# A change to a kernel

A Trainium2 kernel in Tile for eight cores. Each change is traced through the code before it is run; then its result is given, and at the end why.

## The inputs

From the reference program:

~~~python
kernel_name = 'mk_xattn_ffn_d1_seqx_r4_beda4d'
~~~

The reference program's inputs, by name, type and shape, before any split over the cores:

~~~text
x: bfloat16 [4, 512, 512]
ctx_1024: bfloat16 [4, 512, 256]
fside_BxSx2_0: bfloat16 [4, 512, 2]
L0_xattn_Wq: bfloat16 [512, 512]
L0_xattn_Wkv: bfloat16 [256, 1024]
L0_xattn_Wout: bfloat16 [512, 512]
L0_xattn_bout: bfloat16 [512]
L0_ffn_w1: bfloat16 [2048, 512]
L0_ffn_w2: bfloat16 [512, 2048]
L0_ffn_gamma: bfloat16 [512]
~~~

## The kernel

This version passes the check below.

~~~python
import ml_dtypes
import numpy as np
import concourse.bass as bass
import concourse.tile as tile
from concourse import mybir
from concourse.libnrt import PhysicalAddress, get_dma_mask_from_physical
F32 = mybir.dt.float32
F16 = mybir.dt.float16
BF = mybir.dt.bfloat16
ALU = mybir.AluOpType
ACT = mybir.ActivationFunctionType
AX = mybir.AxisListType
ENG = mybir.EngineType
MAGIC = 12582912.0
GROUPS = [list(range(8))]
def input_shard_spec():
    b = ("core_a", "core_b")
    e = ("core_a", "core_b", "hbm")
    return {
        "x": (b, "hbm", None),
        "ctx_1024": (b, None, None),
        "fside_BxSx2_0": (b, None, None),
        "L0_ffn_w1": (e, None),
        "L0_ffn_w2": (None, e),
    }
def _consts():
    row = np.arange(128)
    dd = np.arange(16)
    freq = 10000.0 ** (-np.arange(4) / 4.0) / (2 * np.pi)
    fr = freq[(dd % 8) // 2]
    f32c = np.zeros((128, 80), np.float32)
    f32c[:, 56], f32c[:, 57] = 1e-5, 1e-11
    f32c[:, 0:16] = fr[None, :]
    f32c[:, 16:32] = 0.25
    f32c[:, 32:48] = np.where(dd % 2 == 0, 0.5, 0.0)[None, :]
    f32c[:, 48:56] = (row // 16)[:, None] == np.arange(8)[None, :]
    return np.eye(128).astype(ml_dtypes.bfloat16), f32c
def kernel(tc, ins, outs):
    nc = tc.nc
    x, ctx, pos = ins["x"], ins["ctx_1024"], ins["fside_BxSx2_0"]
    Wq, Wkv, Wout = ins["L0_xattn_Wq"], ins["L0_xattn_Wkv"], ins["L0_xattn_Wout"]
    bout, w1, w2, gamma = ins["L0_xattn_bout"], ins["L0_ffn_w1"], ins["L0_ffn_w2"], ins["L0_ffn_gamma"]
    out = outs[0]
    identc, f32c = _consts()
    identd = nc.inline_tensor(identc, name="identc")
    f32d = nc.inline_tensor(f32c, name="f32c")
    V, P, S, T = nc.vector, nc.gpsimd, nc.scalar, nc.tensor
    with (
        tc.tile_pool(name="sb", bufs=1) as sb,
        tc.tile_pool(name="wk", bufs=2) as wk,
        tc.psum_pool(name="psq", bufs=2) as psq,
        tc.psum_pool(name="psu", bufs=2) as psu,
        tc.psum_pool(name="psm", bufs=2) as psm,
        tc.manual_schedule(engines={ENG.PE, ENG.Activation, ENG.DVE, ENG.Pool, ENG.SP}),
    ):
        def sbt(shape, dt, name):
            return sb.tile(shape, dt, name=name)
        ident = sbt([128, 128], BF, "ident")
        ident16 = sbt([128, 128], F16, "ident16")
        cst = sbt([128, 80], F32, "cst")
        pos6 = sbt([128, 6, 2], BF, "pos6")
        xt = sbt([128, 2, 512], BF, "xt")
        ct = sbt([128, 4, 256], BF, "ct")
        wq = sbt([128, 4, 512], BF, "wq")
        wk_ = sbt([128, 2, 512], BF, "wk_")
        wv = sbt([128, 2, 512], BF, "wv")
        wo = sbt([128, 4, 512], BF, "wo")
        w1s = sbt([128, 2, 512], BF, "w1s")
        w2s = sbt([128, 4, 256], BF, "w2s")
        gam = sbt([128, 512], BF, "gam")
        bo = sbt([1, 512], BF, "bo")
        wkvv = Wkv.rearrange("(c p) f -> p c f", p=128)
        wqv = Wq.rearrange("(c p) f -> p c f", p=128)
        pid = S.partition_id()
        S.dma_start(out=pos6[:, 4:6, :], in_=pos[0, bass.ds((pid % 2) * 256, 256), :].rearrange("(p t) c -> p t c", t=2))
        D = nc.sync.dma_start
        D(out=xt[:], in_=x[0].rearrange("(p t) f -> p t f", t=2))
        D(out=pos6[:, 0:4, :], in_=pos[0].rearrange("(p t) c -> p t c", t=4))
        D(out=cst[:], in_=f32d[:, :])
        D(out=ct[:], in_=ctx[0].rearrange("(p t) f -> p t f", t=4))
        D(out=ident[:], in_=identd[:, :])
        D(out=wk_[:, :, 0:256], in_=wkvv[:, :, 0:256])
        D(out=wq[:, :, 0:256], in_=wqv[:, :, 0:256])
        D(out=wv[:], in_=wkvv[:, :, 512:1024])
        D(out=wk_[:, :, 256:512], in_=wkvv[:, :, 256:512])
        D(out=wq[:, :, 256:512], in_=wqv[:, :, 256:512])
        D(out=w1s[:], in_=w1.rearrange("(c p) f -> p c f", p=128))
        D(out=w2s[:], in_=w2.rearrange("(c p) f -> p c f", p=128))
        D(out=wo[:], in_=Wout.rearrange("(c p) f -> p c f", p=128))
        D(out=bo[:], in_=bout[:].unsqueeze(0))
        D(out=gam[:], in_=gamma[:].partition_broadcast(128))
        one = sbt([128, 1], F32, "one")
        junk = sbt([128, 512], BF, "junk")
        vaug = sbt([128, 4, 32, 18], BF, "vaug")
        onesf = sbt([128, 128], F32, "onesf")
        ones1 = sbt([1, 128], BF, "ones1")
        maskb = sbt([128, 8, 128], BF, "maskb")
        warm = sbt([128, 512], BF, "warm")
        V.memset(warm[:], 0.0)
        V.memset(one[:], 0.0)
        V.memset(vaug[:, :, :, 16], 1.0)
        V.memset(ones1[:], 1.0)
        V.memset(onesf[:], 1.0)
        S.activation(junk[:, 0:1], one[:], ACT.Sin)
        tab = sbt([128, 6, 2, 16], F32, "tab")
        turns = sbt([128, 6, 2, 16], F32, "turns")
        rnd = sbt([128, 192], F32, "rnd")
        fr = cst[:, 0:16].rearrange("p (c j) -> p c j", c=2).unsqueeze(1).to_broadcast([128, 6, 2, 8])
        st = sbt([128, 6], F32, "st")
        mv = sbt([128, 2], F32, "mv")
        var = sbt([128, 2], F32, "var")
        sm1 = sbt([128, 1], F32, "sm1")
        nm1 = sbt([128, 1], F32, "nm1")
        xc = sbt([128, 2, 512], BF, "xc")
        rstd = sbt([128, 2], F32, "rstd")
        V.bn_stats(st[:], xt[:, 0, :])
        V.bn_aggr(mv[:], st[:])
        V.tensor_scalar(xc[:, 0, :], xt[:, 0, :], mv[:, 0:1], None, ALU.subtract)
        V.tensor_copy(var[:, 0:1], mv[:, 1:2])
        for s in range(2):
            V.tensor_tensor(turns[:, :, s, :].rearrange("p t (c j) -> p t c j", c=2),
                            pos6[:].unsqueeze(3).to_broadcast([128, 6, 2, 8]), fr, ALU.mult)
        tf = turns[:].rearrange("p t s d -> p t (s d)")
        V.tensor_tensor(tf, tf, cst[:, 16:48].unsqueeze(1).to_broadcast([128, 6, 32]), ALU.add)
        tf = turns[:].rearrange("p t s d -> p (t s d)")
        V.tensor_scalar(rnd[:], tf, MAGIC, MAGIC, ALU.add, ALU.subtract)
        V.tensor_tensor(rnd[:], tf, rnd[:], ALU.subtract)
        S.activation(junk[:], xt[:, 1, :], ACT.Copy, accum_out=sm1[:])
        S.activation(nm1[:], sm1[:], ACT.Copy, scale=-1.0 / 512)
        S.activation(xc[:, 1, :], xt[:, 1, :], ACT.Identity, bias=nm1[:])
        pw_ = psm.tile([128, 512], F32, name="pwarm", tag="m")
        for _ in range(8):
            T.matmul(pw_[:], lhsT=warm[:, 0:128], rhs=warm[:], start=True, stop=True)
        cT = sbt([128, 2, 512], BF, "cT")
        xT = sbt([128, 4, 256], BF, "xT")
        pc = psq.tile([128, 2, 512], BF, name="ptc", tag="L")
        for c in range(2):
            for t in range(4):
                T.transpose(pc[:, c, 128 * t : 128 * t + 128], ct[:, t, 128 * c : 128 * c + 128], ident[:])
        px = psq.tile([128, 2, 4, 128], BF, name="ptx", tag="L")
        for t in range(2):
            for c in range(4):
                T.transpose(px[:, t, c, :], xc[:, t, 128 * c : 128 * c + 128], ident[:])
        for c in range(2):
            S.copy(cT[:, c, :], pc[:, c, :])
        S.activation(tab[:].rearrange("p t s d -> p (t s d)"), rnd[:], ACT.Sin, scale=2 * np.pi)
        S.preload_act_table_set("natural_log_exp_and_others")
        for t in range(2):
            V.tensor_copy(xT[:, :, 128 * t : 128 * t + 128], px[:, t])
        lnv = sbt([128, 2], F32, "lnv")
        S.activation(junk[:], xc[:, 1, :], ACT.Square, scale=512.0**-0.5, accum_out=var[:, 1:2])
        S.activation(lnv[:], var[:], ACT.Ln, bias=cst[:, 56:57])
        S.activation(rstd[:], lnv[:], ACT.Exp, scale=-0.5)
        V.tensor_copy(maskb[:], cst[:, 48:56].unsqueeze(2).to_broadcast([128, 8, 128]))
        kT, qm = {}, {}
        hold = {}
        tabk = tab[:, 0:4]
        tabq = sbt([128, 2, 2, 16], F32, "tabq")
        def rope(a, tb, nt, dst, nm, add=V):
            av_ = a.rearrange("p t (h d) -> p t h d", d=16)
            m1 = wk.tile([128, nt, 8, 16], BF, name="m1" + nm)
            m2 = wk.tile([128, nt, 8, 16], BF, name="m2" + nm)
            V.tensor_tensor(m1[:], av_, tb[:, :, 0, :].unsqueeze(2).to_broadcast([128, nt, 8, 16]), ALU.mult)
            for s in range(2):
                V.tensor_tensor(m2[:, :, :, s::2], av_[:, :, :, 1 - s :: 2],
                                tb[:, :, 1, s::2].unsqueeze(2).to_broadcast([128, nt, 8, 8]), ALU.mult)
            add.tensor_tensor(dst, m1[:].rearrange("p t h d -> p (t h d)"), m2[:].rearrange("p t h d -> p (t h d)"), ALU.add)
        def kpe(g):
            a = psm.tile([128, 4, 128], F32, name="ka", tag="m")
            for t in range(4):
                for c in range(2):
                    T.matmul(a[:, t, :], lhsT=cT[:, c, 128 * t : 128 * t + 128], rhs=wk_[:, c, 128 * g : 128 * g + 128], start=c == 0, stop=c == 1)
            hold["ka", g] = a
            hold["k", g] = wk.tile([128, 512], BF, name="kr")
            kT[g] = sbt([128, 512], BF, f"kT{g}")
        def krope(g, lo=0, hi=4, add=V):
            rope(hold["ka", g][:, lo:hi, :], tabk[:, lo:hi], hi - lo, hold["k", g][:, 128 * lo : 128 * hi], f"k{hi - lo}", add)
        def ktr(g, E, lo=0, hi=4, pool=psm, tag="m"):
            pt = pool.tile([128, 512], BF, name="ktp", tag=tag)
            for t in range(lo, hi):
                T.transpose(pt[:, 128 * t : 128 * t + 128], hold["k", g][:, 128 * t : 128 * t + 128], ident[:])
            E(kT[g][:, 128 * lo : 128 * hi], pt[:, 128 * lo : 128 * hi])
        def qpe(g):
            a = psm.tile([128, 2, 128], F32, name="qa", tag="m")
            for t in range(2):
                for c in range(4):
                    T.matmul(a[:, t, :], lhsT=xT[:, c, 128 * t : 128 * t + 128], rhs=wq[:, c, 128 * g : 128 * g + 128], start=c == 0, stop=c == 3)
            hold["qa", g] = a
            hold["q", g] = wk.tile([128, 256], BF, name="qr")
            hold["qT", g] = wk.tile([128, 256], BF, name="qT")
            qm[g] = sbt([128, 8, 256], BF, f"qm{g}")
        def qrope(g, lo=0, hi=2, add=V):
            rope(hold["qa", g][:, lo:hi, :], tabq[:, lo:hi], hi - lo, hold["q", g][:, 128 * lo : 128 * hi], f"q{hi - lo}", add)
        def qtr(g, E, lo=0, hi=2, pool=psm, tag="m"):
            pt = pool.tile([128, 256], BF, name="qtp", tag=tag)
            for t in range(lo, hi):
                T.transpose(pt[:, 128 * t : 128 * t + 128], hold["q", g][:, 128 * t : 128 * t + 128], ident[:])
            E(hold["qT", g][:, 128 * lo : 128 * hi], pt[:, 128 * lo : 128 * hi])
        def mask(g, t, h0=0, h1=8):
            n = h1 - h0
            V.tensor_tensor(qm[g][:, h0:h1, 128 * t : 128 * t + 128],
                            hold["qT", g][:, 128 * t : 128 * t + 128].unsqueeze(1).to_broadcast([128, n, 128]),
                            maskb[:, h0:h1, :], ALU.mult)
        vps = {}
        def vpe(t2):
            a = psq.tile([128, 2, 512], F32, name="va", tag="L")
            for i in range(2):
                t = 2 * t2 + i
                for c in range(2):
                    T.matmul(a[:, i, :], lhsT=cT[:, c, 128 * t : 128 * t + 128], rhs=wv[:, c, :], start=c == 0, stop=c == 1)
                vps[t] = a[:, i, :]
        def vev(t, E):
            E(vaug[:, t, :, 0:16], vps[t].rearrange("p (h d) -> p h d", d=16))
        Lt, Pt, U = {}, {}, {}
        order = [(0, 0), (1, 0), (0, 1), (1, 1), (0, 2), (0, 3), (1, 2), (1, 3)]
        steps = [(t, g, kt) for t, g in order for kt in range(4)]
        def qk(s):
            t, g, kt = steps[s]
            L = psq.tile([128, 2, 512], F32, name="L")
            for i in range(2):
                T.matmul(L[:, i, :], lhsT=kT[g][:, 128 * kt : 128 * kt + 128],
                         rhs=qm[g][:, 4 * i : 4 * i + 4, 128 * t : 128 * t + 128], start=True, stop=True)
            Lt[s] = L
        def ex(s):
            p = wk.tile([128, 8, 128], BF, name="Pt", bufs=3)
            S.activation(p[:].rearrange("p h q -> p (h q)"), Lt[s][:].rearrange("p a b -> p (a b)"), ACT.Exp, scale=0.25)
            Pt[s] = p
        def av(s):
            t, g, kt = steps[s]
            if kt == 0:
                U[t, g] = psu.tile([128, 8, 17], F32, name="U")
            for h in range(8):
                T.matmul(U[t, g][:, h, :], lhsT=Pt[s][:, h, :], rhs=vaug[:, kt, 8 * g + h, 0:17],
                         start=(kt == 0 and h == 0), stop=kt == 3, skip_group_check=True)
        an = sbt([128, 2, 512], BF, "an")
        aT = sbt([128, 4, 256], BF, "aT")
        def norm(t, g):
            u = U[t, g]
            rc = wk.tile([128, 8], F32, name="rc")
            V.reciprocal(rc[:], u[:, :, 16])
            V.tensor_tensor(an[:, t, 128 * g : 128 * g + 128].rearrange("p (h d) -> p h d", d=16), u[:, :, 0:16],
                            rc[:].unsqueeze(2).to_broadcast([128, 8, 16]), ALU.mult)
        def atr(t, g0, g1, E):
            pt = psm.tile([128, g1 - g0, 128], BF, name="atp", tag="m")
            for g in range(g0, g1):
                T.transpose(pt[:, g - g0, :], an[:, t, 128 * g : 128 * g + 128], ident[:])
            E(aT[:, g0:g1, 128 * t : 128 * t + 128], pt[:])
        W = {}
        def wsum():
            ab = sbt([128, 2], F32, "ab")
            V.tensor_reduce(ab[:, 0:1], w1s[:].rearrange("p a b -> p (a b)"), AX.X, ALU.add, apply_absolute_value=True)
            V.tensor_reduce(ab[:, 1:2], w2s[:].rearrange("p a b -> p (a b)"), AX.X, ALU.add, apply_absolute_value=True)
            aball = sbt([128, 8, 2], F32, "aball")
            with tc.collective(replica_groups=GROUPS, shared_outs=[aball[:]], sems=1) as cc:
                (recv,) = cc.sems
                inc = cc.remote_dma_broadcast_einops(aball[:], ab[:], remote_sem=recv, repeat="R p f -> S p R f")
                cc.wait_inc(recv, inc, acquire=[aball[:]])
            W["aball"] = aball
        mean = sbt([128, 2], F32, "mean")
        mean127 = sbt([128, 2], F32, "mean127")
        sc = sbt([128, 2], F32, "sc")
        lim = sbt([128, 2, 2], F32, "lim")
        part = sbt([128, 2], F32, "part")
        def wpart():
            V.tensor_reduce(part[:], W["aball"][:].rearrange("p r f -> p f r"), AX.X, ALU.add)
        def wscale():
            pt = psm.tile([128, 2], F32, name="ptot", tag="m")
            T.matmul(pt[:], lhsT=onesf[:], rhs=part[:], start=True, stop=True)
            V.tensor_scalar(mean[:], pt[:], 1.0 / (2048 * 512), 1e-5, ALU.mult, ALU.max)
            V.reciprocal(sc[:], mean[:])
            V.tensor_scalar(mean127[:], mean[:], 1.0 / 127.0, None, ALU.mult)
            for j, f in enumerate((1.25, -1.25)):
                V.tensor_scalar(lim[:, j, :], mean[:], f, None, ALU.mult)
        def wclip(i):
            w = (w1s if i == 0 else w2s)[:].rearrange("p a b -> p (a b)")
            c = wk.tile([128, 1024], BF, name="wc", bufs=1)
            r = wk.tile([128, 1024], F16, name="wr")
            V.tensor_scalar(c[:], w, lim[:, 0, i : i + 1], lim[:, 1, i : i + 1], ALU.min, ALU.max)
            V.tensor_scalar(r[:], c[:], sc[:, i : i + 1], 1536.0, ALU.mult, ALU.add)
            W["r", i] = r
            W["t", i] = sbt([128, 1024], BF, f"wt{i}")
        def wtr(i, h, E):
            pt = psm.tile([128, 512], F16, name="pw", tag="m")
            r = W["r", i]
            for j in range(4):
                if i == 0:
                    c, o = 2 * h + j // 2, j % 2
                    src = r[:, 512 * o + 128 * c : 512 * o + 128 * c + 128]
                else:
                    src = r[:, 256 * j + 128 * h : 256 * j + 128 * h + 128]
                T.transpose(pt[:, 128 * j : 128 * j + 128], src, ident16[:])
            V.tensor_scalar(W["t", i][:, 512 * h : 512 * h + 512], pt[:], 1536.0, None, ALU.subtract)
        def wsend(i):
            ev = sbt([128, 8, 1024], BF, f"wt{i}all")
            with tc.collective(replica_groups=GROUPS, shared_outs=[ev[:]], sems=1) as cc:
                (recv,) = cc.sems
                inc = cc.remote_dma_broadcast_einops(ev[:], W["t", i][:], remote_sem=recv, repeat="R p f -> S p R f")
                cc.wait_inc(recv, inc, acquire=[ev[:]])
            W["all", i] = ev
        y2 = sbt([128, 2, 512], BF, "y2")
        F = {}
        def wouta(t):
            a = psm.tile([128, 512], F32, name="wo_ps", tag="m")
            T.matmul(a[:], lhsT=ident[:], rhs=xt[:, t, :], start=True, stop=False)
            T.matmul(a[:], lhsT=ones1[:], rhs=bo[:], start=False, stop=False)
            F["y1p", t] = a
        def woutb(t, g):
            T.matmul(F["y1p", t][:], lhsT=aT[:, g, 128 * t : 128 * t + 128], rhs=wo[:, g, :], start=False, stop=g == 3)
        def ln2a(t):
            a = F["y1p", t]
            y1 = sbt([128, 512], F32, f"y1_{t}")
            F["y1", t] = y1
            s6 = sbt([128, 6], F32, f"s6{t}")
            m2 = sbt([128, 2], F32, f"m2v{t}")
            lv = sbt([128, 1], F32, f"lv{t}")
            sinv = sbt([128, 1], F32, f"sinv{t}")
            V.bn_stats(s6[:], a[:])
            V.bn_aggr(m2[:], s6[:])
            F["ln", t] = m2, lv, sinv
        def ln2b(t):
            a, y1 = F["y1p", t], F["y1", t]
            m2, lv, sinv = F["ln", t]
            S.activation(lv[:], m2[:, 1:2], ACT.Ln, bias=cst[:, 57:58], scale=1.0 + 1e-6)
            S.activation(sinv[:], lv[:], ACT.Exp, scale=-0.5)
            S.copy(y1[:], a[:])
            gz = sbt([128, 512], F32, f"gz{t}")
            V.scalar_tensor_tensor(gz[:], a[:], m2[:, 0:1], gam[:], ALU.subtract, ALU.mult)
            am = sbt([128, 1], F32, f"am{t}")
            V.tensor_reduce(am[:], gz[:], AX.X, ALU.max, apply_absolute_value=True)
            A = sbt([128, 1], F32, f"A{t}")
            rA = sbt([128, 1], F32, f"rA{t}")
            dq = sbt([128, 1], F32, f"dq{t}")
            V.tensor_scalar(A[:], am[:], sinv[:], 1e-5, ALU.mult, ALU.max)
            V.reciprocal(rA[:], A[:])
            V.scalar_tensor_tensor(rA[:], rA[:], 127.0, sinv[:], ALU.mult, ALU.mult)
            zq = sbt([128, 512], F16, f"zq{t}")
            V.tensor_scalar(zq[:], gz[:], rA[:], 1536.0, ALU.mult, ALU.add)
            V.tensor_scalar(dq[:], A[:], mean127[:, 0:1], None, ALU.mult)
            F["zq", t], F["dq", t] = zq, dq
        def ztr(t):
            pt = psm.tile([128, 4, 128], F16, name="ptz", tag="m")
            for c in range(4):
                T.transpose(pt[:, c, :], F["zq", t][:, 128 * c : 128 * c + 128], ident16[:])
            zT = sbt([128, 4, 128], BF, f"zT{t}")
            V.tensor_scalar(zT[:], pt[:], 1536.0, None, ALU.subtract)
            F["zT", t] = zT
            F["hh", t] = sbt([128, 2048], BF, f"hh{t}")
            F["hm", t] = sbt([128, 4], F32, f"hm{t}")
            F["hq", t] = sbt([128, 2048], F16, f"hq{t}")
            F["hT", t] = sbt([128, 16, 128], BF, f"hT{t}")
        def ffn1(t, b):
            w1v = W["all", 0][:].rearrange("p r (c o) -> p r c o", c=4)
            a = psq.tile([128, 2, 512], F32, name="hp", tag="L")
            for i in range(2):
                for c in range(4):
                    T.matmul(a[:, i, :], lhsT=F["zT", t][:, c, :], rhs=w1v[:, 4 * b + 2 * i : 4 * b + 2 * i + 2, c, :], start=c == 0, stop=c == 3)
            F["hp", t, b] = a
        def gelu(t, b):
            for i in range(2):
                o = 1024 * b + 512 * i
                S.activation(F["hh", t][:, o : o + 512], F["hp", t, b][:, i, :], ACT.Gelu, scale=F["dq", t][:])
        def hmax(t, b):
            for i in range(2):
                o = 1024 * b + 512 * i
                V.tensor_reduce(F["hm", t][:, 2 * b + i : 2 * b + i + 1], F["hh", t][:, o : o + 512], AX.X, ALU.max, apply_absolute_value=True)
        def hquant(t):
            hh, hm, hq = F["hh", t], F["hm", t], F["hq", t]
            A2 = sbt([128, 1], F32, f"A2{t}")
            rA2 = sbt([128, 1], F32, f"rA2{t}")
            dq2 = sbt([128, 1], F32, f"dq2{t}")
            V.tensor_reduce(A2[:], hm[:], AX.X, ALU.max)
            V.tensor_scalar(A2[:], A2[:], 1.0 / 127.0, 1e-5 / 127.0, ALU.mult, ALU.max)
            V.reciprocal(rA2[:], A2[:])
            for b in range(4):
                V.tensor_scalar(hq[:, 512 * b : 512 * b + 512], hh[:, 512 * b : 512 * b + 512], rA2[:], 1536.0, ALU.mult, ALU.add)
            V.tensor_scalar(dq2[:], A2[:], mean[:, 1:2], None, ALU.mult)
            F["dq2", t] = dq2
        def htr(t, b):
            pt = psm.tile([128, 4, 128], F16, name="pth", tag="m")
            for c in range(4):
                T.transpose(pt[:, c, :], F["hq", t][:, 128 * (4 * b + c) : 128 * (4 * b + c) + 128], ident16[:])
            dst = F["hT", t][:, 4 * b : 4 * b + 4, :]
            if b % 2 == 0:
                S.activation(dst, pt[:], ACT.Copy, bias=-1536.0)
            else:
                V.tensor_scalar(dst, pt[:], 1536.0, None, ALU.subtract)
        def ffn2(t, b):
            w2v = W["all", 1][:].rearrange("p r (c o) -> p r c o", c=2)
            if b == 0:
                F["acc", t] = psu.tile([128, 512], F32, name="acc", tag="U")
            for c in range(4 * b, 4 * b + 4):
                T.matmul(F["acc", t][:], lhsT=F["hT", t][:, c, :], rhs=w2v[:, c // 2, c % 2, :], start=c == 0, stop=c == 15)
        def yout(t):
            V.scalar_tensor_tensor(y2[:, t, :], F["acc", t][:], F["dq2", t][:], F["y1", t][:], ALU.mult, ALU.add)
        gall = sbt([128, 8, 2, 512], BF, "gall")
        P.memset(gall[:], 0.0)
        def to_rank0(arm):
            base = arm.logical - arm.logical % 8
            pas = [p for p in map(PhysicalAddress.from_phys, range(arm.pa.phys // 8 * 8, arm.pa.phys // 8 * 8 + 8))]
            rank = {p.to_logical() - base: p for p in pas}
            return arm.logical % 8, rank, lambda r: get_dma_mask_from_physical(rank[r].phys, rank[0].phys)
        def send(cc, i, whole, slot, src):
            for arm in tc.SwitchCoreId([ENG.Pool], n=128):
                me, rank, mask = to_rank0(arm)
                if me == 0:
                    cc.wait_entry_barrier(synchronizes=[whole])
                    cc.wait_inc(cc.sems[i], sum(mask(r).bit_count() for r in range(1, 8)), acquire=[whole])
                else:
                    cc.remote_dma(slot(me), src, remote_sem=cc.sems[i], pid=rank[0].pnc, routing_id=rank[0].rid, dma_engine_mask=mask(me))
        vc = V.tensor_copy
        kpe(0)
        qpe(0)
        vpe(0)
        vpe(1)
        krope(0, 0, 2)
        for t in range(2):
            V.tensor_scalar(tabq[:, t], tab[:, 4 + t], rstd[:, t : t + 1], None, ALU.mult)
        qrope(0, 0, 1)
        vev(0, S.copy)
        vev(1, S.copy)
        ktr(0, S.copy, 0, 2, psu, "U")
        qtr(0, S.copy, 0, 1, psu, "U")
        krope(0, 2, 4)
        mask(0, 0, 0, 4)
        mask(0, 0, 4, 8)
        vev(2, S.copy)
        vev(3, S.copy)
        ktr(0, S.copy, 2, 4, psu, "U")
        kpe(1)
        qrope(0, 1, 2)
        V.tensor_copy(ident16[:], ident[:])
        L = lambda f, *a: (lambda: f(*a))
        beside = {
            0: [L(qtr, 0, vc, 1, 2), L(mask, 0, 1), L(krope, 1)],
            1: [L(qpe, 1), L(qrope, 1)],
            4: [L(ktr, 1, vc), L(kpe, 2)],
            5: [L(qtr, 1, vc), L(mask, 1, 0), L(norm, 0, 0), L(mask, 1, 1), L(krope, 2, 0, 4, P)],
            6: [L(qpe, 2), L(qrope, 2, 0, 2, P)],
            7: [wsum],
            8: [L(norm, 1, 0)],
            9: [L(ktr, 2, vc), L(kpe, 3)],
            10: [L(qtr, 2, vc), L(mask, 2, 0), L(mask, 2, 1), L(krope, 3, 0, 4, P)],
            11: [L(qpe, 3), L(qrope, 3, 0, 2, P), L(norm, 0, 1)],
            13: [wpart],
            15: [wscale, L(ktr, 3, vc)],
            16: [L(qtr, 3, vc), L(mask, 3, 0), L(mask, 3, 1), L(norm, 1, 1), L(wclip, 0), L(wclip, 1)],
            19: [L(wtr, 0, 0, 0)],
            20: [L(wtr, 0, 1, 0), L(wsend, 0), L(norm, 0, 2)],
            21: [L(wtr, 1, 0, 0)],
            22: [L(wtr, 1, 1, 0), L(wsend, 1)],
            23: [L(atr, 0, 0, 3, vc), L(wouta, 0)],
            24: [L(woutb, 0, 0), L(norm, 0, 3)],
            25: [L(woutb, 0, 1)],
            26: [L(woutb, 0, 2), L(atr, 0, 3, 4, vc)],
            27: [L(woutb, 0, 3), L(ln2a, 0)],
            28: [L(norm, 1, 2)],
            29: [L(ln2b, 0)],
            30: [L(atr, 1, 0, 3, vc), L(wouta, 1), L(woutb, 1, 0), L(woutb, 1, 1), L(woutb, 1, 2)],
        }
        qk(0)
        qk(1)
        for s in range(32):
            ex(s)
            if s + 2 < 32:
                qk(s + 2)
            av(s)
            for f in beside.get(s, ()):
                f()
        norm(1, 3)
        ztr(0)
        atr(1, 3, 4, vc)
        woutb(1, 3)
        for b in range(2):
            ffn1(0, b)
        ln2a(1)
        ln2b(1)
        S.activation(junk[:, 0:1], one[:], ACT.Gelu)
        gelu(0, 0)
        gelu(0, 1)
        ztr(1)
        hmax(0, 0)
        hmax(0, 1)
        hquant(0)
        for b in range(2):
            ffn1(1, b)
            gelu(1, b)
            hmax(1, b)
        for b in range(2):
            htr(0, b)
            ffn2(0, b)
        hquant(1)
        for b in range(2, 4):
            htr(0, b)
            ffn2(0, b)
        yout(0)
        for b in range(4):
            htr(1, b)
            ffn2(1, b)
        yout(1)
        with tc.collective(replica_groups=GROUPS, shared_outs=[gall[:]], sems=1) as cc:
            send(cc, 0, gall[:], lambda r: gall[:, r], y2[:])
        ov = out[:].flatten_outer_dims().rearrange("(r p t) f -> p r t f", r=8, t=2)
        nc.sync.dma_start(out=ov[:, 0:1], in_=y2[:].unsqueeze(1))
        nc.sync.dma_start(out=ov[:, 1:4], in_=gall[:, 1:4])
        nc.sync.dma_start(out=ov[:, 4:8], in_=gall[:, 4:8])
~~~

## The check

Each version is built for the chip and then run in the instruction-level simulator with its race detector on. The run must end, and the outputs must be finite and agree with the reference within bounds. A version can fail by a data race, a semaphore race, a deadlock, NaN or inf, wrong values, a read of memory that it has not written, or a refusal by the build. The simulator fills memory that was never written with NaN and refuses most reads of bytes that still belong to an earlier tile. Tile gives a tile its slot at its first write; tiles of one tag take their slots in the order in which the code first writes them, while other ready work may be reordered; a deadlock over slots is found when the kernel is built.

## Change 1, to the kernel above

~~~diff
--- before.py
+++ after.py
@@ -48,13 +48,17 @@
     with (
         tc.tile_pool(name="sb", bufs=1) as sb,
         tc.tile_pool(name="wk", bufs=2) as wk,
-        tc.psum_pool(name="psq", bufs=2) as psq,
-        tc.psum_pool(name="psu", bufs=2) as psu,
-        tc.psum_pool(name="psm", bufs=2) as psm,
+        tc.psum_pool(name="psq", bufs=3) as psq,
+        tc.psum_pool(name="psu", bufs=1) as psu,
+        tc.psum_pool(name="psm", bufs=1) as psm,
         tc.manual_schedule(engines={ENG.PE, ENG.Activation, ENG.DVE, ENG.Pool, ENG.SP}),
     ):
         def sbt(shape, dt, name):
             return sb.tile(shape, dt, name=name)
+        M = psm.tile([128, 512], F32, name="M")
+        Ub = psu.tile([128, 512], F32, name="Ub")
+        def mh(i, dt, n):
+            return M[:, 256 * i : 256 * i + 256].bitcast(dt)[:, 0:n]
         ident = sbt([128, 128], BF, "ident")
         ident16 = sbt([128, 128], F16, "ident16")
         cst = sbt([128, 80], F32, "cst")
@@ -128,7 +132,7 @@
         S.activation(junk[:], xt[:, 1, :], ACT.Copy, accum_out=sm1[:])
         S.activation(nm1[:], sm1[:], ACT.Copy, scale=-1.0 / 512)
         S.activation(xc[:, 1, :], xt[:, 1, :], ACT.Identity, bias=nm1[:])
-        pw_ = psm.tile([128, 512], F32, name="pwarm", tag="m")
+        pw_ = psq.tile([128, 512], F32, name="pwarm", tag="L")
         for _ in range(8):
             T.matmul(pw_[:], lhsT=warm[:, 0:128], rhs=warm[:], start=True, stop=True)
         cT = sbt([128, 2, 512], BF, "cT")
@@ -165,8 +169,8 @@
                 V.tensor_tensor(m2[:, :, :, s::2], av_[:, :, :, 1 - s :: 2],
                                 tb[:, :, 1, s::2].unsqueeze(2).to_broadcast([128, nt, 8, 8]), ALU.mult)
             add.tensor_tensor(dst, m1[:].rearrange("p t h d -> p (t h d)"), m2[:].rearrange("p t h d -> p (t h d)"), ALU.add)
-        def kpe(g):
-            a = psm.tile([128, 4, 128], F32, name="ka", tag="m")
+        def kpe(g, a=None):
+            a = M[:].rearrange("p (t f) -> p t f", t=4) if a is None else a
             for t in range(4):
                 for c in range(2):
                     T.matmul(a[:, t, :], lhsT=cT[:, c, 128 * t : 128 * t + 128], rhs=wk_[:, c, 128 * g : 128 * g + 128], start=c == 0, stop=c == 1)
@@ -175,13 +179,13 @@
             kT[g] = sbt([128, 512], BF, f"kT{g}")
         def krope(g, lo=0, hi=4, add=V):
             rope(hold["ka", g][:, lo:hi, :], tabk[:, lo:hi], hi - lo, hold["k", g][:, 128 * lo : 128 * hi], f"k{hi - lo}", add)
-        def ktr(g, E, lo=0, hi=4, pool=psm, tag="m"):
-            pt = pool.tile([128, 512], BF, name="ktp", tag=tag)
+        def ktr(g, E, lo=0, hi=4):
+            pt = mh(0, BF, 512)
             for t in range(lo, hi):
                 T.transpose(pt[:, 128 * t : 128 * t + 128], hold["k", g][:, 128 * t : 128 * t + 128], ident[:])
             E(kT[g][:, 128 * lo : 128 * hi], pt[:, 128 * lo : 128 * hi])
-        def qpe(g):
-            a = psm.tile([128, 2, 128], F32, name="qa", tag="m")
+        def qpe(g, a=None):
+            a = M[:, 256:512].rearrange("p (t f) -> p t f", t=2) if a is None else a
             for t in range(2):
                 for c in range(4):
                     T.matmul(a[:, t, :], lhsT=xT[:, c, 128 * t : 128 * t + 128], rhs=wq[:, c, 128 * g : 128 * g + 128], start=c == 0, stop=c == 3)
@@ -191,8 +195,8 @@
             qm[g] = sbt([128, 8, 256], BF, f"qm{g}")
         def qrope(g, lo=0, hi=2, add=V):
             rope(hold["qa", g][:, lo:hi, :], tabq[:, lo:hi], hi - lo, hold["q", g][:, 128 * lo : 128 * hi], f"q{hi - lo}", add)
-        def qtr(g, E, lo=0, hi=2, pool=psm, tag="m"):
-            pt = pool.tile([128, 256], BF, name="qtp", tag=tag)
+        def qtr(g, E, lo=0, hi=2):
+            pt = mh(1, BF, 256)
             for t in range(lo, hi):
                 T.transpose(pt[:, 128 * t : 128 * t + 128], hold["q", g][:, 128 * t : 128 * t + 128], ident[:])
             E(hold["qT", g][:, 128 * lo : 128 * hi], pt[:, 128 * lo : 128 * hi])
@@ -228,7 +232,8 @@
         def av(s):
             t, g, kt = steps[s]
             if kt == 0:
-                U[t, g] = psu.tile([128, 8, 17], F32, name="U")
+                i = s // 4 % 2
+                U[t, g] = Ub[:, 136 * i : 136 * i + 136].rearrange("p (h d) -> p h d", d=17)
             for h in range(8):
                 T.matmul(U[t, g][:, h, :], lhsT=Pt[s][:, h, :], rhs=vaug[:, kt, 8 * g + h, 0:17],
                          start=(kt == 0 and h == 0), stop=kt == 3, skip_group_check=True)
@@ -241,10 +246,13 @@
             V.tensor_tensor(an[:, t, 128 * g : 128 * g + 128].rearrange("p (h d) -> p h d", d=16), u[:, :, 0:16],
                             rc[:].unsqueeze(2).to_broadcast([128, 8, 16]), ALU.mult)
         def atr(t, g0, g1, E):
-            pt = psm.tile([128, g1 - g0, 128], BF, name="atp", tag="m")
+            if g0 == 3:
+                pt = Ub[:, 272:336].bitcast(BF).rearrange("p (g q) -> p g q", g=1)
+            else:
+                pt = mh(0, BF, 128 * (g1 - g0)).rearrange("p (g q) -> p g q", q=128)
             for g in range(g0, g1):
                 T.transpose(pt[:, g - g0, :], an[:, t, 128 * g : 128 * g + 128], ident[:])
-            E(aT[:, g0:g1, 128 * t : 128 * t + 128], pt[:])
+            E(aT[:, g0:g1, 128 * t : 128 * t + 128], pt)
         W = {}
         def wsum():
             ab = sbt([128, 2], F32, "ab")
@@ -264,9 +272,9 @@
         def wpart():
             V.tensor_reduce(part[:], W["aball"][:].rearrange("p r f -> p f r"), AX.X, ALU.add)
         def wscale():
-            pt = psm.tile([128, 2], F32, name="ptot", tag="m")
-            T.matmul(pt[:], lhsT=onesf[:], rhs=part[:], start=True, stop=True)
-            V.tensor_scalar(mean[:], pt[:], 1.0 / (2048 * 512), 1e-5, ALU.mult, ALU.max)
+            pt = M[:, 0:2]
+            T.matmul(pt, lhsT=onesf[:], rhs=part[:], start=True, stop=True)
+            V.tensor_scalar(mean[:], pt, 1.0 / (2048 * 512), 1e-5, ALU.mult, ALU.max)
             V.reciprocal(sc[:], mean[:])
             V.tensor_scalar(mean127[:], mean[:], 1.0 / 127.0, None, ALU.mult)
             for j, f in enumerate((1.25, -1.25)):
@@ -280,7 +288,7 @@
             W["r", i] = r
             W["t", i] = sbt([128, 1024], BF, f"wt{i}")
         def wtr(i, h, E):
-            pt = psm.tile([128, 512], F16, name="pw", tag="m")
+            pt = mh(h, F16, 512)
             r = W["r", i]
             for j in range(4):
                 if i == 0:
@@ -289,7 +297,7 @@
                 else:
                     src = r[:, 256 * j + 128 * h : 256 * j + 128 * h + 128]
                 T.transpose(pt[:, 128 * j : 128 * j + 128], src, ident16[:])
-            V.tensor_scalar(W["t", i][:, 512 * h : 512 * h + 512], pt[:], 1536.0, None, ALU.subtract)
+            V.tensor_scalar(W["t", i][:, 512 * h : 512 * h + 512], pt, 1536.0, None, ALU.subtract)
         def wsend(i):
             ev = sbt([128, 8, 1024], BF, f"wt{i}all")
             with tc.collective(replica_groups=GROUPS, shared_outs=[ev[:]], sems=1) as cc:
@@ -297,10 +305,10 @@
                 inc = cc.remote_dma_broadcast_einops(ev[:], W["t", i][:], remote_sem=recv, repeat="R p f -> S p R f")
                 cc.wait_inc(recv, inc, acquire=[ev[:]])
             W["all", i] = ev
-        y2 = sbt([128, 2, 512], BF, "y2")
+        y2 = [sbt([128, 512], BF, f"y2{t}") for t in range(2)]
         F = {}
         def wouta(t):
-            a = psm.tile([128, 512], F32, name="wo_ps", tag="m")
+            a = M
             T.matmul(a[:], lhsT=ident[:], rhs=xt[:, t, :], start=True, stop=False)
             T.matmul(a[:], lhsT=ones1[:], rhs=bo[:], start=False, stop=False)
             F["y1p", t] = a
@@ -338,11 +346,11 @@
             V.tensor_scalar(dq[:], A[:], mean127[:, 0:1], None, ALU.mult)
             F["zq", t], F["dq", t] = zq, dq
         def ztr(t):
-            pt = psm.tile([128, 4, 128], F16, name="ptz", tag="m")
+            pt = mh(1, F16, 512).rearrange("p (c q) -> p c q", c=4)
             for c in range(4):
                 T.transpose(pt[:, c, :], F["zq", t][:, 128 * c : 128 * c + 128], ident16[:])
             zT = sbt([128, 4, 128], BF, f"zT{t}")
-            V.tensor_scalar(zT[:], pt[:], 1536.0, None, ALU.subtract)
+            V.tensor_scalar(zT[:], pt, 1536.0, None, ALU.subtract)
             F["zT", t] = zT
             F["hh", t] = sbt([128, 2048], BF, f"hh{t}")
             F["hm", t] = sbt([128, 4], F32, f"hm{t}")
@@ -376,30 +384,37 @@
             V.tensor_scalar(dq2[:], A2[:], mean[:, 1:2], None, ALU.mult)
             F["dq2", t] = dq2
         def htr(t, b):
-            pt = psm.tile([128, 4, 128], F16, name="pth", tag="m")
+            if b == 0:
+                F["pth", t] = psq.tile([128, 16, 128], F16, name="pth", tag="L")
+            pt = F["pth", t][:, 4 * b : 4 * b + 4, :]
             for c in range(4):
                 T.transpose(pt[:, c, :], F["hq", t][:, 128 * (4 * b + c) : 128 * (4 * b + c) + 128], ident16[:])
             dst = F["hT", t][:, 4 * b : 4 * b + 4, :]
             if b % 2 == 0:
-                S.activation(dst, pt[:], ACT.Copy, bias=-1536.0)
+                S.activation(dst, pt, ACT.Copy, bias=-1536.0)
             else:
-                V.tensor_scalar(dst, pt[:], 1536.0, None, ALU.subtract)
-        def ffn2(t, b):
+                V.tensor_scalar(dst, pt, 1536.0, None, ALU.subtract)
+        def ffn2(t, b, lo=0, hi=512):
             w2v = W["all", 1][:].rearrange("p r (c o) -> p r c o", c=2)
-            if b == 0:
-                F["acc", t] = psu.tile([128, 512], F32, name="acc", tag="U")
+            if b == 0 and lo == 0:
+                F["acc", t] = psq.tile([128, 2, 512], F32, name="acc", tag="L")
             for c in range(4 * b, 4 * b + 4):
-                T.matmul(F["acc", t][:], lhsT=F["hT", t][:, c, :], rhs=w2v[:, c // 2, c % 2, :], start=c == 0, stop=c == 15)
-        def yout(t):
-            V.scalar_tensor_tensor(y2[:, t, :], F["acc", t][:], F["dq2", t][:], F["y1", t][:], ALU.mult, ALU.add)
-        gall = sbt([128, 8, 2, 512], BF, "gall")
-        P.memset(gall[:], 0.0)
+                T.matmul(F["acc", t][:, lo // 256, 0 : hi - lo], lhsT=F["hT", t][:, c, :], rhs=w2v[:, c // 2, c % 2, lo:hi], start=c == 0, stop=c == 15)
+        def yout(t, lo=0, hi=512):
+            V.scalar_tensor_tensor(y2[t][:, lo:hi], F["acc", t][:, lo // 256, 0 : hi - lo], F["dq2", t][:], F["y1", t][:, lo:hi], ALU.mult, ALU.add)
+        pieces = [(0, 0, 512), (1, 0, 256), (1, 256, 512)]
+        gall = [sbt([128, 8, hi - lo], BF, f"gall{i}") for i, (t, lo, hi) in enumerate(pieces)]
+        for g_ in gall:
+            P.memset(g_[:], 0.0)
         def to_rank0(arm):
             base = arm.logical - arm.logical % 8
             pas = [p for p in map(PhysicalAddress.from_phys, range(arm.pa.phys // 8 * 8, arm.pa.phys // 8 * 8 + 8))]
             rank = {p.to_logical() - base: p for p in pas}
             return arm.logical % 8, rank, lambda r: get_dma_mask_from_physical(rank[r].phys, rank[0].phys)
-        def send(cc, i, whole, slot, src):
+        ov = out[:].flatten_outer_dims().rearrange("(r p t) f -> p r t f", r=8, t=2)
+        def send(cc, i):
+            t, lo, hi = pieces[i]
+            whole, slot, src = gall[i][:], lambda r: gall[i][:, r, :], y2[t][:, lo:hi]
             for arm in tc.SwitchCoreId([ENG.Pool], n=128):
                 me, rank, mask = to_rank0(arm)
                 if me == 0:
@@ -408,8 +423,9 @@
                 else:
                     cc.remote_dma(slot(me), src, remote_sem=cc.sems[i], pid=rank[0].pnc, routing_id=rank[0].rid, dma_engine_mask=mask(me))
         vc = V.tensor_copy
-        kpe(0)
-        qpe(0)
+        kq0 = psq.tile([128, 2, 512], F32, name="kq0", tag="L")
+        kpe(0, kq0[:, 0].rearrange("p (t f) -> p t f", t=4))
+        qpe(0, kq0[:, 1, 0:256].rearrange("p (t f) -> p t f", t=2))
         vpe(0)
         vpe(1)
         krope(0, 0, 2)
@@ -417,89 +433,89 @@
             V.tensor_scalar(tabq[:, t], tab[:, 4 + t], rstd[:, t : t + 1], None, ALU.mult)
         qrope(0, 0, 1)
         vev(0, S.copy)
+        ktr(0, S.copy, 0, 2)
+        qtr(0, S.copy, 0, 1)
         vev(1, S.copy)
-        ktr(0, S.copy, 0, 2, psu, "U")
-        qtr(0, S.copy, 0, 1, psu, "U")
         krope(0, 2, 4)
         mask(0, 0, 0, 4)
         mask(0, 0, 4, 8)
+        ktr(0, S.copy, 2, 4)
         vev(2, S.copy)
         vev(3, S.copy)
-        ktr(0, S.copy, 2, 4, psu, "U")
-        kpe(1)
         qrope(0, 1, 2)
         V.tensor_copy(ident16[:], ident[:])
         L = lambda f, *a: (lambda: f(*a))
         beside = {
-            0: [L(qtr, 0, vc, 1, 2), L(mask, 0, 1), L(krope, 1)],
-            1: [L(qpe, 1), L(qrope, 1)],
-            4: [L(ktr, 1, vc), L(kpe, 2)],
-            5: [L(qtr, 1, vc), L(mask, 1, 0), L(norm, 0, 0), L(mask, 1, 1), L(krope, 2, 0, 4, P)],
-            6: [L(qpe, 2), L(qrope, 2, 0, 2, P)],
-            7: [wsum],
+            0: [L(qtr, 0, vc, 1, 2), L(mask, 0, 1)],
+            1: [L(kpe, 1), L(krope, 1)],
+            2: [L(qpe, 1), L(qrope, 1)],
+            4: [L(ktr, 1, vc)],
+            5: [L(qtr, 1, vc), L(mask, 1, 0), L(norm, 0, 0), L(mask, 1, 1)],
+            6: [L(kpe, 2), L(krope, 2, 0, 4, P)],
+            7: [L(qpe, 2), L(qrope, 2, 0, 2, P), wsum],
             8: [L(norm, 1, 0)],
-            9: [L(ktr, 2, vc), L(kpe, 3)],
-            10: [L(qtr, 2, vc), L(mask, 2, 0), L(mask, 2, 1), L(krope, 3, 0, 4, P)],
-            11: [L(qpe, 3), L(qrope, 3, 0, 2, P), L(norm, 0, 1)],
-            13: [wpart],
-            15: [wscale, L(ktr, 3, vc)],
-            16: [L(qtr, 3, vc), L(mask, 3, 0), L(mask, 3, 1), L(norm, 1, 1), L(wclip, 0), L(wclip, 1)],
-            19: [L(wtr, 0, 0, 0)],
-            20: [L(wtr, 0, 1, 0), L(wsend, 0), L(norm, 0, 2)],
-            21: [L(wtr, 1, 0, 0)],
-            22: [L(wtr, 1, 1, 0), L(wsend, 1)],
-            23: [L(atr, 0, 0, 3, vc), L(wouta, 0)],
-            24: [L(woutb, 0, 0), L(norm, 0, 3)],
-            25: [L(woutb, 0, 1)],
-            26: [L(woutb, 0, 2), L(atr, 0, 3, 4, vc)],
-            27: [L(woutb, 0, 3), L(ln2a, 0)],
+            10: [L(ktr, 2, vc)],
+            11: [L(qtr, 2, vc), L(mask, 2, 0), L(mask, 2, 1)],
+            12: [L(kpe, 3), L(krope, 3, 0, 4, P)],
+            13: [L(qpe, 3), L(norm, 0, 1), L(qrope, 3, 0, 2, P), wpart],
+            15: [L(ktr, 3, vc)],
+            16: [L(qtr, 3, vc), L(mask, 3, 0), L(mask, 3, 1)],
+            17: [wscale, L(norm, 1, 1), L(wclip, 0), L(wclip, 1)],
+            19: [L(wtr, 0, 0, 0), L(wtr, 0, 1, 0), L(wsend, 0)],
+            20: [L(norm, 0, 2)],
+            21: [L(wtr, 1, 0, 0), L(wtr, 1, 1, 0), L(wsend, 1)],
+            24: [L(norm, 0, 3)],
+            25: [L(atr, 0, 0, 4, vc)],
+            26: [L(wouta, 0), L(woutb, 0, 0), L(woutb, 0, 1)],
+            27: [L(woutb, 0, 2), L(woutb, 0, 3), L(ln2a, 0)],
             28: [L(norm, 1, 2)],
             29: [L(ln2b, 0)],
-            30: [L(atr, 1, 0, 3, vc), L(wouta, 1), L(woutb, 1, 0), L(woutb, 1, 1), L(woutb, 1, 2)],
+            31: [L(ztr, 0), L(atr, 1, 0, 3, vc), L(wouta, 1)] + [L(woutb, 1, g) for g in range(3)],
         }
-        qk(0)
-        qk(1)
+        for s in range(3):
+            qk(s)
         for s in range(32):
             ex(s)
-            if s + 2 < 32:
-                qk(s + 2)
+            if s + 3 < 32:
+                qk(s + 3)
             av(s)
             for f in beside.get(s, ()):
                 f()
-        norm(1, 3)
-        ztr(0)
-        atr(1, 3, 4, vc)
-        woutb(1, 3)
-        for b in range(2):
-            ffn1(0, b)
-        ln2a(1)
-        ln2b(1)
-        S.activation(junk[:, 0:1], one[:], ACT.Gelu)
-        gelu(0, 0)
-        gelu(0, 1)
-        ztr(1)
-        hmax(0, 0)
-        hmax(0, 1)
-        hquant(0)
-        for b in range(2):
-            ffn1(1, b)
-            gelu(1, b)
-            hmax(1, b)
-        for b in range(2):
-            htr(0, b)
-            ffn2(0, b)
-        hquant(1)
-        for b in range(2, 4):
-            htr(0, b)
-            ffn2(0, b)
-        yout(0)
-        for b in range(4):
-            htr(1, b)
-            ffn2(1, b)
-        yout(1)
-        with tc.collective(replica_groups=GROUPS, shared_outs=[gall[:]], sems=1) as cc:
-            send(cc, 0, gall[:], lambda r: gall[:, r], y2[:])
-        ov = out[:].flatten_outer_dims().rearrange("(r p t) f -> p r t f", r=8, t=2)
-        nc.sync.dma_start(out=ov[:, 0:1], in_=y2[:].unsqueeze(1))
-        nc.sync.dma_start(out=ov[:, 1:4], in_=gall[:, 1:4])
-        nc.sync.dma_start(out=ov[:, 4:8], in_=gall[:, 4:8])
+        with tc.collective(replica_groups=GROUPS, shared_outs=[g_[:] for g_ in gall], sems=3) as cc:
+            norm(1, 3)
+            atr(1, 3, 4, vc)
+            woutb(1, 3)
+            ln2a(1)
+            ln2b(1)
+            for b in range(2):
+                ffn1(0, b)
+            S.activation(junk[:, 0:1], one[:], ACT.Gelu)
+            gelu(0, 0)
+            gelu(0, 1)
+            ztr(1)
+            hmax(0, 0)
+            hmax(0, 1)
+            hquant(0)
+            for b in range(2):
+                ffn1(1, b)
+                gelu(1, b)
+                hmax(1, b)
+            for b in range(4):
+                htr(0, b)
+            hquant(1)
+            for b in range(4):
+                ffn2(0, b)
+            yout(0)
+            send(cc, 0)
+            for b in range(4):
+                htr(1, b)
+            for h in range(2):
+                for b in range(4):
+                    ffn2(1, b, 256 * h, 256 * h + 256)
+                yout(1, 256 * h, 256 * h + 256)
+                send(cc, 1 + h)
+        D(out=ov[:, 0, 0], in_=y2[0][:])
+        D(out=ov[:, 1:8, 0], in_=gall[0][:, 1:8])
+        for h in range(2):
+            D(out=ov[:, 0, 1, 256 * h : 256 * h + 256], in_=y2[1][:, 256 * h : 256 * h + 256])
+            D(out=ov[:, 1:8, 1, 256 * h : 256 * h + 256], in_=gall[1 + h][:, 1:8])
~~~

### Trace

1. Hunks in order.
 - Pools: psq 2→3, psu 2→1, psm 2→1. New fixed tiles `M` (psm) and `Ub` (psu), with `mh(i, dt, n)` a 1 KiB half of `M`.
 - `pwarm` moves to psq tag "L".
 - `kpe`, `ktr`, `qpe`, `qtr` use `M` or halves of it; `kpe`/`qpe` accept a passed view.
 - `av`: `U` becomes one of two 136-column windows of `Ub`.
 - `atr`: `Ub[:, 272:336]` for g0 == 3, else `mh(0)`.
 - `wscale`, `wtr`, `wouta`, `ztr` use `M`.
 - `y2` and `gall` become lists of 2 and 3 tiles.
 - `htr` writes one psq tile `pth` per t; `ffn2`/`yout` take a column range and `acc` moves to psq.
 - `send` uses `pieces[i]`; one collective with 3 semaphores wraps the tail.
 - `kq0` holds the first K and Q products.
 - Prologue and `beside` are rearranged; `qk` runs 3 steps ahead instead of 2.
 - Output DMAs are split in six.

2. PSUM space. A psq tile is 2×512×4 = 4096 bytes, two banks; three of them take 6. `M` and `Ub` take one each: 8 of 8. `pth` is 16×128×2 = 4096 bytes and fits the same slot. SBUF: `y2` is still 2 KiB per partition, `gall` 8+4+4 = 16 KiB as before. Closed by these sums.

3. psq slots. First writes run pwarm, ptc, ptx, kq0, va, va, L0, L1, L2. L0 needs one of the slots of `kq0` and the two va tiles, whose last readers, `qrope(0, 1, 2)` and the `vev` copies, are written before `qk(0)`. L3 is written at s=0 after `ex(0)`, the last reader of L0. Tail: hp(0,0), hp(0,1), hp(1,0), hp(1,1), pth0, acc0, pth1, acc1. hp(1,1) takes the slot of hp(0,0), read by `gelu(0, 0)`, written earlier. acc0 follows `gelu(1, ·)`. No slot waits on a later instruction.

4. `Ub`. Group j = s//4 uses columns 136*(j%2). At s=4 the `start` of h=0 clears the bits of the whole bank. Does that harm group 0? Its last matmul is at s=3, so nothing of it accumulates any more, and the Trainium skill's PSUM page says the clear touches bits, not data. Heads 1..7 find clear bits and overwrite. Window reuse: `norm(0, 0)` at 5 before s=8; `norm(1, 0)` at 8 before 12; `norm(0, 1)` at 13 before 16; `norm(1, 1)` at 17 before 20; `norm(0, 2)` at 20 before 24; `norm(0, 3)` at 24 before 28; `norm(1, 2)` at 28. The Vector read and the PE writes share a bank, but Tile serialises same-bank pairs of two engines within a tensor. `Ub[:, 272:336]` receives transposes only after group 7 has ended.

5. `M`. Step 1 `kpe(1)` fills it, `krope(1)` reads it, then at step 2 `qpe(1)` overwrites columns 256:512. The read is written first, so the write waits. `ktr(1)` at 4 writes half 0, and `qtr(1)` at 5 half 1 after `qrope(1)`. The wouta(0) sum opens at 26 and closes at 27; no other writer of `M` lies between. `ln2b(0)` reads it at 29. At 31, `ztr(0)` and `atr(1, 0, 3)` come before `wouta(1)`; then `woutb(1, 3)` follows with only `Ub` transposes between. `ztr(1)` comes after `ln2b(1)`. The sums survive.

6. `qk` lookahead. The loop is now `ex(s)`, then `qk(s + 3)`, then `av(s)`, and only then `for f in beside.get(s, ())`. So anything qk(n) reads must be produced by `beside` at n−4 or earlier. Checks, with `order` as (t, g):
 - n=3: `kT[0]` and `qm[0]` for t=0 come from the prologue, with `ktr(0, S.copy, 2, 4)` before `qk(0)`.
 - n=4, (1,0), issued at s=1: needs `mask(0, 1)`, in `beside[0]`. Met.
 - n=8, (0,1), issued at s=5: needs `kT[1]` from `ktr(1)` in `beside[4]`, met, and `qm[1][..., 0:128]` from `mask(1, 0)`, which is in `beside[5]`. That runs after `qk(8)`.

7. Is there another writer of `qm[1]` before it? `qm[g] = sbt(...)` in `qpe(1)` at step 2 only creates the tile, so the name exists and Python raises no KeyError. `mask` is the only function that writes `qm`. `mask(1, 0)` and `mask(1, 1)` are both in `beside[5]`. No memset touches it. `qtr(1)`, which fills `hold["qT", 1]`, is in `beside[5]` too.

8. By hand at s=5: ex(5); qk(8) with `steps[8] = (0, 1, 0)`, so `rhs=qm[1][:, 0:4, 0:128]` and then heads 4:8; av(5); qtr(1); mask(1, 0). The passing code issued qk(8) at s=6, one trip after `beside[5]`, so the deeper lookahead consumed the whole margin. Can Tile repair this by reordering? Dependencies follow traced access order: the read comes first, so the mask becomes a write after a read and waits for qk(8). `manual_schedule` also names PE and DVE. The matmul therefore reads a tile with no earlier write, on every schedule.

9. Remaining groups. n=12, (1,1), at s=9: `mask(1, 1)` at 5. n=16, (0,2), at s=13: `ktr(2)` at 10 and `mask(2, 0)` at 11. n=20, (0,3), at s=17: `ktr(3)` at 15, `mask(3, 0)` at 16. n=24 and n=28 use masks from 11 and 16. Only group 2 at kt=0 is early; qk(9) at s=6 is already after the mask.

10. Weights. `wpart` at 13 follows `wsum` at 7; `wscale` at 17 follows `qtr(3)` at 16, and `wclip` follows it. `wtr` for h=0,1 uses the two halves of `M`. `W["all", 0]` is set at 19, before `ffn1`. Sound.

11. Tail. `ffn2(1, b, 256, 512)` writes `acc[:, 1, 0:256]`, the second bank, while `yout` reads the first; each half has its own start at c=0. `pieces` match the `gall` widths 512, 256, 256, and the output slices cover both t rows. `gall` is zeroed by Pool, so other ranks read defined bytes. Each send uses its own `cc.sems[i]`. Whether three `wait_entry_barrier` calls in one collective are accepted is not visible in the printed lines.

12. Forecast. The certain fault is qk(8) reading `qm[1]` before `mask(1, 0)` has written any of it. It is met early in the attention loop, well before the new collective. The form is a read of memory never written; a builder refusal of a read with no preceding write, or NaN from the filled memory reaching `L`, are the nearby alternative reports of the same fault.

Verdict before the run: it reads memory that it has not written, or goes out of bounds (chance of passing: 4 in 100).

### Result

The version read memory that it had not written, or went out of bounds.

~~~text
concourse.bass_interp.WorkerFailure: Worker process crashed during simulation: 1 (exit code 1), 2 (exit code 1), 3 (exit code 1), 4 (exit code 1), 5 (exit code 1), 6 (exit code 1), 7 (exit code 1), 8 (exit code 1)
Worker 1 raised RuntimeError: Attempt to read data for sbuf tensor qm1_386 (id: 75) accessed memory that's uninitialized
(The other workers' errors are in this exception's `raised`, and on stderr.)
~~~

## Trying a fix

Steps 6 to 8 found this fault. The `qm1` of the message is `qm[1]`: `qk(8)`, issued at s=5, reads it before `mask(1, 0)` in `beside[5]`. The repair puts `qtr(1)` and that mask in `beside[4]`, keeping the lookahead of three; step 9 clears the other groups.

~~~diff
--- before.py
+++ after.py
@@ -450,6 +450,6 @@
             1: [L(kpe, 1), L(krope, 1)],
             2: [L(qpe, 1), L(qrope, 1)],
-            4: [L(ktr, 1, vc)],
-            5: [L(qtr, 1, vc), L(mask, 1, 0), L(norm, 0, 0), L(mask, 1, 1)],
+            4: [L(ktr, 1, vc), L(qtr, 1, vc), L(mask, 1, 0)],
+            5: [L(norm, 0, 0), L(mask, 1, 1)],
             6: [L(kpe, 2), L(krope, 2, 0, 4, P)],
             7: [L(qpe, 2), L(qrope, 2, 0, 2, P), wsum],
~~~

At s=4 the transpose has its source from `qrope(1)` at s=2, and `mask(1, 0)` fills all eight heads of columns 0:128 before `qk(8)`. `mask(1, 1)` at s=5 still precedes `qk(12)` at s=9. `ktr(1)` and `qtr(1)` use separate halves of `M`, so no tile or slot is added. The remaining risk is a fault hidden until now, above all the three sends with three entry-barrier waits in one collective. Chance of passing: 84 in 100.

The patched version passed the check.

The pass confirms the cause and shows that nothing else in the change stops the check, the three sends in one collective included; the patched version was not run on a chip. The patch cures the fault and keeps the lookahead of three. It gives up only the later place of `qtr(1)` and `mask(1, 0)`, which now precede `ex(5)`, `qk(8)` and `av(5)`; they stood before `norm(0, 0)` already. Another place to mend would be `qk(8)` itself, issued after `beside[5]`.

## Why change 1 failed

The rule: dependencies follow the order in which the code traces the accesses, so a read traced before the first write of its bytes has no producer to wait for, and the later write only waits for the read. Before the change, `qk(s + 2)` issued `qk(8)` at s=6, one trip after the mask, and that margin alone protected the read.

A chip would be harmed as well (not run): the matmuls of `qk(8)` would take whatever SBUF held, so the scores of head group 1 for query tile 0 and key tile 0 would be wrong. This follows from the code's order.

The trace in hindsight. The forecast was right. Step 8 decided it, and steps 6 and 7 supplied the order and the sole writer. Recounted, the other lookahead checks of steps 6 and 9 hold, and so do the total of 8 banks and the finding that no slot of psq waits on a later instruction. Step 11 left open whether several `wait_entry_barrier` calls in one collective are accepted; the patched version differs from the failing one only in the `beside` entries 4 and 5, so its pass settles that for the check. Step 12 still allowed a refusal by the build or NaN; the message settles the form as an uninitialized read.

To carry over. When a software pipeline's lookahead grows, list for each first read the trip that now issues it and check that the producer is traced before it, either in an earlier trip or above the read in the same trip.
